# A change to a kernel

A Trainium2 kernel in raw Bass. Each change is traced through the code before it is run; then its result is given, and at the end why.

## The inputs

From the reference program:

~~~python
kernel_name = 'mk_macaron_d2_jaxref_r8_0a67de'
~~~

The reference program's inputs, by name, type and shape:

~~~text
L0_attn_hidden_states: float32 [16, 256, 256]
L0_attn_Wq: float32 [256, 1024]
L0_attn_Wk: float32 [256, 1024]
L0_attn_Wv: float32 [256, 2048]
L0_attn_Wg: float32 [256, 2048]
L0_attn_Ws: float32 [256, 1024]
L0_attn_Wo: float32 [2048, 256]
L0_attn_g_norm_weight: float32 [128]
L0_ffn_gate_w: float32 [64, 256]
L0_ffn_w_gate: float32 [64, 256, 128]
L0_ffn_w_up: float32 [64, 256, 128]
L0_ffn_w_down: float32 [64, 128, 256]
L1_attn_Wi: float32 [256, 256]
L1_attn_Wf: float32 [256, 256]
L1_attn_Wg: float32 [256, 256]
L1_attn_Wo: float32 [256, 256]
L1_attn_gnorm_w: float32 [256]
L1_ffn_lut: float32 [16]
L1_ffn_gate_idx: int32 [688, 256]
L1_ffn_up_idx: int32 [688, 256]
L1_ffn_down_idx: int32 [256, 688]
~~~

## The kernel

This version passes the check below. Parts that the changes do not touch are left out, as marked.

~~~python
import itertools
from contextlib import ExitStack
import concourse.bass as bass
from concourse import mybir
F32 = mybir.dt.float32
F32R = mybir.dt.float32r
U32 = mybir.dt.uint32
I32 = mybir.dt.int32
ALU = mybir.AluOpType
ACT = mybir.ActivationFunctionType
AX = mybir.AxisListType
P = 128
# ... lines 13 to 16 left out
NTILE = NTOK // P
E, F, CAP = 64, 128, 128
# ... lines 19 to 63 left out
def constants(nc, mem):
# ... lines 65 to 77 left out
    def make(pool):
# ... lines 79 to 105 left out
        nc.gpsimd.tensor_scalar(c["slot_half"][:, :], c["slot_col"][:, :], 0.5, None, ALU.add).then_inc(s_cut, 1)
        nc.gpsimd.tensor_scalar(c["slot_pad"][:, :], c["slot_col"][:, :], float(NTOK - P + 1), None, ALU.add).then_inc(s_cut, 1)
# ... lines 108 to 110 left out
def moe_router(nc, cst, tag, past, x_src, gate_w, rows, fresh, slot_tok, behind=(), make=None, late=()):
# ... lines 112 to 119 left out
    with ExitStack() as ctx:
# ... lines 121 to 190 left out
        with nc.Block(no_gpsimd_drain=True) as block:
# ... lines 192 to 274 left out
            def _(pool):
# ... lines 276 to 281 left out
                def scales(j):
# ... lines 283 to 287 left out
                    nc.gpsimd.tensor_scalar(ve[:, k, :], mv[:, k, :, 1], EPS, None, ALU.add).then_inc(shifted, 1)
# ... lines 289 to 306 left out
            def _(dve):
# ... lines 308 to 341 left out
                for j in range(NJ):
# ... lines 343 to 348 left out
                    nc.vector.reduce_sum(den[:, j % 2, :], ex[:, j % 2, :, :], axis=AX.X).then_inc(den_ok, 1)
# ... lines 350 to 358 left out
                nc.vector.tensor_tensor(out=passed[:, :], in0=total[:, :], in1=local[:, :, P + 1], op=ALU.add).then_inc(passed_ok, 1)
# ... lines 360 to 385 left out
                for signed in (by_four[:, 0:split, 1], by_four[:, :, 3]):
                    nc.vector.tensor_scalar(signed, signed, 0.5, float(P // 2), ALU.mult, ALU.add).then_inc(halved, 1)
                nc.vector.tensor_scalar(fill[:, :], tbase[:, :], 0.0, cst["slot_pad"][:, 0:1], ALU.is_equal, ALU.mult).then_inc(filled, 1)
                dve.wait_ge(halved, 2)
                nc.vector.scalar_tensor_tensor(out=tok[:, :], in0=count[:, :], scalar=-1.0, in1=tbase[:, :],
                                               op0=ALU.add, op1=ALU.add).then_inc(tokened, 1)
                dve.wait_ge(filled, 1)
                dve.wait_ge(tokened, 1)
                nc.vector.tensor_tensor(out=slot_tok[:, :], in0=tok[:, :], in1=fill[:, :], op=ALU.add).then_inc(tabled, 1)
# ... lines 395 to 444 left out
                pe.wait_ge(total_ok, 1)
                nc.tensor.matmul(psG[:, 0, 0:NG], cst["earlier"][:, :], total[:, :], start=True, stop=True).then_inc(lo_ps, 1)
                for k in range(4 * len(TRIPLES)):
                    ps, first, n, e4 = picked_bank(k)
                    pe.wait_ge(holds_ok, first + n)
                    pe.wait_ge(spread, max(first + n, GB * max(0, k - 2) if k < NB else 0))
                    if k >= NB:
                        pe.wait_ge(counted[by_sign(k - NB)], rank(k - NB) + 1)
                    own = slice(32 * e4, 32 * e4 + 32)
                    for r in range(n):
                        mm = nc.tensor.matmul(ps[:, r, :], holds[own, first + r, :], local[own, first + r, 0:P + 1], start=True, stop=True)
                    mm.then_inc(picked[by_sign(k)], 1)
        past.held.close()
    return mem
def as_source(piece):
    return piece["raw"].rearrange("p (c n) -> p c n", n=piece["src"].shape[2])
def moe_experts(nc, cst, tag, past, rows, w_gate, w_up, w_down, slot_tok, stream_a, stream_b, pool_dma, run, wide=None, scales_here=None, turns=None):
    U = 8
    V = 8
    W = 4
    AHEAD = 6
    with ExitStack() as ctx:
        mem = Mem(nc, ctx, tag)
        wg = mem.sb("wg", [P, V, DC, F])
        wu = mem.sb("wu", [P, V, DC, F])
        wd = mem.sb("wd", [P, V, D])
        xg = mem.sb("xg", [P, U, ROW])
        xgT = mem.sb("xgT", [P, 2, DC, CAP])
        sil = mem.sb("sil", [P, 2, CAP])
        hT = mem.sb("hT", [P, 2, CAP])
        y = mem.sb("y", [P, W, D])
        psX = [mem.ps(f"psX{u}", [P, DC, CAP]) for u in range(2)]
        psH = [mem.ps(f"psH{u}", [P, 2, CAP]) for u in range(2)]
        psY = [mem.ps(f"psY{u}", [P, D]) for u in range(2)]
        w_here = [mem.sem(f"w_here{k}") for k in range(V)]
        got, added = pool_dma
        got0, added0 = 16 * run * (E // U), 16 * run * (E // 2)
        down = mem.sem("down")
        turned, xgT_ok, hid, silued, gated, y_ok = (
            mem.sem2(n) for n in ("turned", "xgT_ok", "hid", "silued", "gated", "y_ok"))
        streams = [stream_a, stream_b]
        if wide:
            pieces, load_at = wide
            piece_high, piece_low = mem.sem("piece_high"), mem.sem("piece_low")
        else:
            pieces = []
        groups, loads = turns if turns else ([], [])
        if groups:
            psW = [mem.ps(f"psW{u}", [P, 4 * P]) for u in range(2)]
            raw_here, raw_turned, high_ok, left_ps = mem.sem("raw_here"), mem.sem("raw_turned"), mem.sem("high_ok"), mem.sem("left_ps")
        def group_at(e):
            k, r = divmod(e - 12, 3)
            return k if e >= 12 and r == 0 and k < len(groups) else None
        def group_of(k):
            high, low, srcs, row = groups[k]
            return high, low, srcs, psW[k % 2][row:row + high.shape[0], 0:high.shape[1]]
        def half_at(e):
            k, r = divmod(e - 8, 6)
            return 2 * k + r // 2 if e >= 8 and r in (0, 2) and k < len(pieces) else None
        def half_of(h):
            piece = pieces[h // 2]
            at = slice((h % 2) * (PIECE // 2), (h % 2 + 1) * (PIECE // 2))
            return piece["raw"][:, at], piece["high"][:, at], piece["low"][:, at], piece["scale"]
        wgv = w_gate.rearrange("e (c p) f -> e p c f", p=P)
        wuv = w_up.rearrange("e (c p) f -> e p c f", p=P)
        with nc.Block(no_gpsimd_drain=True) as block:
            @block.sync
            def _(sp):
                for e in range(E):
                    k = e % V
                    if e >= V:
                        sp.wait_ge(down, e - V + 1)
                    sp.dma_start(wg[:, k, :, :], wgv[e]).then_inc(w_here[k], 16)
                    sp.dma_start(wu[:, k, :, :], wuv[e]).then_inc(w_here[k], 16)
                    sp.dma_start(wd[:, k, :], w_down[e]).then_inc(w_here[k], 16)
                    if 2 <= e < 2 + len(loads):
                        sp.dma_start(*loads[e - 2]).then_inc(raw_here, 16)
            @block.gpsimd
            def _(pool):
                def fetch(e):
                    if e >= U:
                        pool.wait_ge(y_ok[e % 2], (e - U) // 2 + 1)
                    pool.indirect_dma_start(out=xg[:, e % U, :], out_offset=None, in_=rows,
                                            in_offset=bass.IndirectOffsetOnAxis(ap=slot_tok[:, e:e + 1], axis=0)).then_inc(got[e % U], 16)
                def scatter(e):
                    u = e % 2
                    pool.wait_ge(y_ok[u], e // 2 + 1)
                    if e >= 2:
                        pool.wait_ge(added[u], added0 + 16 * (e // 2))
                    pool.indirect_dma_start(out=streams[u], out_offset=bass.IndirectOffsetOnAxis(ap=slot_tok[:, e:e + 1], axis=0),
                                            in_=y[:, e % W, :], in_offset=None, compute_op=ALU.add).then_inc(added[u], 16)
                for e in range(AHEAD):
                    fetch(e)
                past.clear(pool)
                for e in range(E):
                    if e + AHEAD < E:
                        fetch(e + AHEAD)
                    scatter(e)
                for u in range(2):
                    pool.wait_ge(added[u], added0 + 16 * (E // 2))
            @block.tensor
            def _(pe):
                def rows_turned(e):
                    u, n = e % 2, e // 2
                    pe.wait_ge(got[e % U], got0 + 16 * (e // U) + 16)
                    if n > 0:
                        pe.wait_ge(xgT_ok[u], n)
                    for c in range(DC):
                        nc.tensor.transpose(psX[u][:, c, :], xg[:, e % U, c * P:(c + 1) * P], cst["ident"][:, :]).then_inc(turned[u], 1)
                def hidden(e):
                    u, n = e % 2, e // 2
                    pe.wait_ge(w_here[e % V], 48 * (e // V) + 48)
                    pe.wait_ge(xgT_ok[u], n + 1)
                    if n > 0:
                        pe.wait_ge(gated[u], n)
                    for g, w in enumerate((wg, wu)):
                        for c in range(DC):
                            mm = nc.tensor.matmul(psH[u][:, g, :], w[:, e % V, c, :], xgT[:, u, c, :],
                                                  start=(c == 0), stop=(c == DC - 1))
                        mm.then_inc(hid[u], 1)
                def result(e):
                    u, n = e % 2, e // 2
                    pe.wait_ge(gated[u], n + 1)
                    if n > 0:
                        pe.wait_ge(y_ok[u], n)
                    nc.tensor.matmul(psY[u][:, :], hT[:, u, :], wd[:, e % V, :], start=True, stop=True).then_inc(down, 1)
                def turn_group(k):
                    high, low, srcs, ps = group_of(k)
                    pe.wait_ge(raw_here, 16 * len(loads))
                    if k >= 2:
                        pe.wait_ge(left_ps, k - 1)
                    at = 0
                    for src in srcs:
                        rows, cols = src.shape
                        mm = nc.tensor.transpose(psW[k % 2][0:cols, at:at + rows], src, cst["ident"][0:rows, 0:rows])
                        at += rows
                    mm.then_inc(raw_turned, 1)
                rows_turned(0)
                for e in range(E):
                    if e + 1 < E:
                        rows_turned(e + 1)
                    hidden(e)
                    if e > 0:
                        result(e - 1)
                    if group_at(e) is not None:
                        turn_group(group_at(e))
                result(E - 1)
            @block.scalar
            def _(act):
                def high_part(h):
                    raw, high, low, scale = half_of(h)
                    act.wait_ge(pieces[h // 2]["here"], 16)
                    if scale is not None:
                        act.wait_ge(scales_here, 16 * 2)
                    nc.scalar.activation(high, raw, ACT.Copy, scale=1.0 if scale is None else scale).then_inc(piece_high, 1)
                def rows_out(e):
                    u, n = e % 2, e // 2
                    act.wait_ge(turned[u], 2 * n + 2)
                    if n > 0:
                        act.wait_ge(hid[u], 2 * n)
                    nc.scalar.activation(xgT[:, u, :, :], psX[u][:, :, :], ACT.Copy).then_inc(xgT_ok[u], 1)
                def group_high(k):
                    high, low, srcs, ps = group_of(k)
                    if low is not None:
                        act.wait_ge(raw_turned, k + 1)
                        nc.scalar.activation(high, ps, ACT.Copy).then_inc(high_ok, 1)
                rows_out(0)
# ... lines 612 to 627 left out
            def _(dve):
# ... lines 629 to 637 left out
                def weighted(e):
                    u, k = e % 2, e % U
# ... lines 640 to 671 left out
def attention(nc, cst, w, tag, past, stream_a, stream_b, x_out, second, zero_row, indices, looked_up):
# ... lines 673 to 677 left out
    with ExitStack() as ctx:
# ... lines 679 to 740 left out
        with nc.Block(no_gpsimd_drain=True) as block:
# ... lines 742 to 777 left out
            def _(pool):
                def add_stream(b):
                    pool.wait_ge(x_here, 32 * b + 32)
                    nc.gpsimd.tensor_tensor(out=xs, in0=xs, in1=xab[:, 1, :, :], op=ALU.add).then_inc(xs_ok, 1)
                def rstd_of_stream(b):
                    pool.wait_ge(moments, TT * b + TT)
                    nc.gpsimd.tensor_scalar(ve[:, :], mv[:, :, 1], EPS, None, ALU.add).then_inc(shifted, 1)
# ... lines 785 to 791 left out
                def look_up(b, codes):
                    for c in codes:
# ... lines 794 to 800 left out
                        else:
# ... lines 802 to 805 left out
                            nc.gpsimd.tensor_tensor(out=found[:, :, :], in0=found[:, :, :], in1=pick[:, :, :],
                                                    op=ALU.add).then_inc(looked, 1)
# ... lines 808 to 911 left out
            def _(dve):
# ... lines 913 to 934 left out
                def add_output(n):
# ... lines 936 to 939 left out
                    nc.vector.tensor_tensor(out=xacc[:, :, :].rearrange("p t d -> p (t d)"), in0=psC[0],
                                            in1=xacc[:, :, :].rearrange("p t d -> p (t d)"), op=ALU.add).then_inc(acc_ok, 1)
# ... lines 942 to 953 left out
                def gate(m, t):
                    dve.wait_ge(th_ok, TT * m + t + 1)
                    nc.vector.scalar_tensor_tensor(out=tg[:, t, :], in0=tg[:, t, :], scalar=1.0, in1=psA[(1 - m % 2) if t == 0 else m % 2],
                                                   op0=ALU.add, op1=ALU.mult).then_inc(tg_ok, 1)
# ... lines 958 to 960 left out
                def running_sum(m, a):
                    dve.wait_ge(et_ps, m + 1)
                    part = psC[1][:, a * T:(a + 1) * T]
                    nc.vector.tensor_tensor_scan(rz[:, a, :], cst["causal"][:, 1, 0:1].to_broadcast([P, T]), part, 0.0, ALU.mult, ALU.add).then_inc(scan_ok, 1)
# ... lines 965 to 967 left out
                def squares(n):
                    dve.wait_ge(sq_ok, TT * n + TT)
                    nc.vector.reduce_sum(ss[:, :], sq.rearrange("p (s v) -> p s v", v=DV), axis=AX.X).then_inc(ss_ok, 1)
                    dve.wait_ge(ss_ok, n + 1)
                    dve.wait_ge(es_ok, n + 1)
                    nc.vector.scalar_tensor_tensor(out=ms[:, :], in0=ss[:, :], scalar=4.0 / DV, in1=es[:, :],
                                                   op0=ALU.mult, op1=ALU.add).then_inc(ms_ok, 1)
# ... lines 975 to 985 left out
                for n in range(N):
# ... lines 987 to 994 left out
                    nc.vector.reduce_max(mxs[:, :], psC[1].rearrange("p (s m) -> p s m", m=M), axis=AX.X).then_inc(mx_ok, 1)
# ... lines 996 to 999 left out
                    nc.vector.reduce_sum(sm[:, :], ez, axis=AX.X).then_inc(sm_ok, 1)
# ... lines 1001 to 1036 left out
            def _(pe):
# ... lines 1038 to 1112 left out
                def state_of_slots(n):
                    for a in range(NH):
                        for p in range(2):
                            h, r = 2 * a + p, p * M
                            mm = nc.tensor.matmul(psS[r:r + M, a * DV:(a + 1) * DV], em[:, 0, h * M:(h + 1) * M],
                                                  v[:, n % 2, 0, h * DV:(h + 1) * DV], start=True, stop=True)
                    mm.then_inc(st_ps, 1)
                def scores_b(n):
                    pe.wait_ge(pzt_ok, n + 1)
                    pe.wait_ge(et_ok, n + 1)
                    pe.wait_ge(st_ok, n + 1)
                    pe.wait_ge(lnTl_ok, n // QPB + 1)
                    own_scores(emT, pzT, psB, bt_ps)
                def state_read(n, more):
                    if n > 0:
                        pe.wait_ge(otl_ok, NH * n)
                    for a in range(NH):
                        for p in range(2):
                            r = p * M
                            mm = nc.tensor.matmul(psD[:, p, (NH + a) * DV:(NH + a + 1) * DV], pzT[r:r + M, a, P:T], state[r:r + M, a, :],
                                                  start=(a == 0), stop=False, skip_group_check=True)
                    if more:
                        mm.then_inc(below_ps, 1)
                def slots_read(n):
                    if n > 1:
                        pe.wait_ge(acc_ok, n - 1)
                    pe.wait_ge(at_ok, 2 * n + 2)
                    pe.wait_ge(below_ok, 2 * n + 2)
                    for a in range(NH):
                        for t, j in ((0, 0), (1, 0), (1, 1)):
                            for p in range(2):
                                h, r = 2 * a + p, p * M
                                scores = at[:, p, a * TT + t, :] if t == j else below[:, p, a, :]
                                mm = nc.tensor.matmul(psC[0][r:r + M, a * T + t * P:a * T + (t + 1) * P], em[:, j, h * M:(h + 1) * M],
                                                      scores, start=(j == 0), stop=(j == t))
                    mm.then_inc(ok_ps, 1)
                def turn_back(n):
                    pe.wait_ge(okn_ok, n + 1)
                    pe.wait_ge(et_ok, n + 1)
                    for t in range(TT):
                        for a in range(NH):
                            mm = nc.tensor.transpose(psC[1][:, t * HQ * M + a * P:t * HQ * M + (a + 1) * P], okn[:, a, t * P:(t + 1) * P], ident)
                    mm.then_inc(okb_ps, 1)
                def turn_weights(n):
                    pe.wait_ge(pe_ok, n + 1)
                    for t in range(TT):
                        for a in range(NH):
                            mm = nc.tensor.transpose(psC[0][:, a * T + t * P:a * T + (t + 1) * P],
                                                     ez[:, t * HQ + 2 * a:t * HQ + 2 * a + 2, :].rearrange("p h m -> p (h m)"), ident)
                    mm.then_inc(ezt_ps, 1)
                def over_j(n):
                    if n + 1 < N:
                        pe.wait_ge(below_ok, 2 * n + 4)
                    for p in range(2):
                        pe.wait_ge(bt_ok, 2 * n + p + 1)
                        for a in range(NH):
                            for t in range(TT):
                                h = 2 * a + p
                                mm = nc.tensor.matmul(psD[:, p, (t * NH + a) * DV:(t * NH + a + 1) * DV], bt[:, p, a * TT + t, :],
                                                      v[:, n % 2, t, h * DV:(h + 1) * DV], start=False, stop=True, skip_group_check=True)
                    mm.then_inc(ov_ps, 1)
                def turn_output(n):
                    for a in range(NH):
                        pe.wait_ge(o2_ok, NH * n + a + 1)
                        for h in (2 * a, 2 * a + 1):
                            for t in range(TT):
                                mm = nc.tensor.transpose(psD[:, a, (h % 2) * T + t * P:(h % 2) * T + (t + 1) * P],
                                                         o2[:, t, h * DV:(h + 1) * DV], ident)
                        mm.then_inc(ot_ps, 1)
                def output(n):
                    pe.wait_ge(otl_ok, NH * n + NH)
                    for t in range(TT):
                        for h in range(HQ):
                            mm = split_matmul(nc, psC[0][:, t * D:(t + 1) * D], [oT[:, part, h, t * P:(t + 1) * P] for part in range(2)],
                                              [w["o"][part][:, n % QPB * HQ + h, :] for part in range(2)], h == 0, h == HQ - 1)
                    mm.then_inc(out_ps, 1)
                turn_stream(0)
                value(0, 0)
                slots(0)
                value(0, 1)
                query(0)
                key(0)
                turn_exps(0)
                scores_a(0)
                scores_below(0)
                gate(0, 0)
                gate(0, 1)
                for n in range(N):
                    ahead = n + 1 < N
                    slots_read(n)
                    state_of_slots(n)
                    if ahead:
                        value(n + 1, 0)
                        slots(n + 1)
                    turn_back(n)
                    if ahead:
                        value(n + 1, 1)
                        query(n + 1)
                    turn_weights(n)
                    if ahead:
                        turn_exps(n + 1)
                    if n > 0:
                        turn_output(n - 1)
                    if ahead:
                        key(n + 1)
                    scores_b(n)
                    if ahead:
                        scores_a(n + 1)
                        scores_below(n + 1)
                    state_read(n, ahead)
                    if n > 0:
                        output(n - 1)
                    over_j(n)
                    if ahead:
                        gate(n + 1, 0)
                        if (n + 1) % QPB == QPB - 1 and n + 2 < N:
                            turn_stream((n + 1) // QPB + 1)
                        gate(n + 1, 1)
                turn_output(N - 1)
                pe.wait_ge(acc_ok, N - 1)
                output(N - 1)
        past.held.close()
    return mem
def gate_up_groups(w_gu, wguT):
    groups = []
    for c in range(DC):
        cols = slice(c * P, (c + 1) * P)
        whole = [w_gu[k][:, f, cols] for k in range(2) for f in range(FT - 1)]
        tails = [w_gu[0][0:FLAST, FT - 1, cols], w_gu[1][0:UP_AT - FLAST, FT - 1, cols], w_gu[1][0:FLAST, FT - 1, cols]]
        for first in range(0, len(whole), 4):
            srcs = whole[first:first + 4]
            at, end = first * P, (first + len(srcs)) * P
            if end == TAIL:
                srcs, end = srcs + tails, GUW
            groups.append((wguT[:, 0, c, at:end], wguT[:, 1, c, at:end], srcs, 0))
    return groups
def down_groups(w_dn, wdT):
    groups = []
    for first in range(0, FT - 1, 2):
        fs = range(first, min(first + 2, FT - 1))
        srcs = [w_dn[:, c, f * P:(f + 1) * P] for f in fs for c in range(DC)]
        high, low = (wdT[:, part, fs.start:fs.stop, :].rearrange("p f d -> p (f d)") for part in range(2))
        groups.append((high, low, srcs, 0))
    tail = [w_dn[:, c, UPS:UPS + UP_AT + FLAST] for c in range(DC)]
    groups.append((wdT[0:UP_AT + FLAST, 0, FT - 1, :], wdT[0:UP_AT + FLAST, 1, FT - 1, :], tail, 0))
    return groups
def hgrn_groups(raw, whT, woT):
    groups = []
    for k in range(4):
        srcs = [raw[:, k, r, c * P:(c + 1) * P] for c in range(DC) for r in range(DC)]
        if k < 3:
            high, low = (whT[:, part, k, :, :].rearrange("p c d -> p (c d)") for part in range(2))
            groups.append((high, low, srcs, 0))
        else:
            groups.append((woT[:, :, :].rearrange("p c d -> p (c d)"), None, srcs, 0))
    return groups
def split_matmul(nc, out, lhs, rhs, first, last):
    nc.tensor.matmul(out, lhs[0], rhs[0], start=first, stop=False)
    nc.tensor.matmul(out, lhs[0], rhs[1], start=False, stop=False)
    return nc.tensor.matmul(out, lhs[1], rhs[0], start=False, stop=last)
def closing(nc, cst, tag, past, sources, x_out, wguT, wdT, whT, woT, norm_w):
    G = 4
    U = NTILE // G
    W = G * P
    SEQ = W // T
    with ExitStack() as ctx:
        mem = Mem(nc, ctx, tag)
        x1 = mem.sb("x1", [P, 2, G, D])
        xb = mem.sb("xb", [P, G, D])
        x2 = mem.sb("x2", [P, 2, G, D])
        x3 = mem.sb("x3", [P, 2, G, D])
        y = mem.sb("y", [P, G, D])
        bs = mem.sb("bs", [P, 3, G, 6])
        mv = mem.sb("mv", [P, 3, G, 2])
        ve = mem.sb("ve", [P, 3, G])
        rstd = mem.sb("rstd", [P, 3, G])
        ln = mem.sb("ln", [P, 3, G, D])
        lnT = mem.sb("lnT", [P, 3, 2, DC, W], F32R)
        sil = mem.sb("sil", [P, 2, 2, W])
        hs = mem.sb("hs", [P, 2, 2, W])
        hT = mem.sb("hT", [P, 2, FT, W], F32R)
        tf, ti, tg, gate, rest, ai, ag, o, osq, pT = (
            mem.sb(n, [P, DC, W]) for n in "tf ti tg gate rest ai ag o osq pT".split())
        nw = mem.sb("nw", [P, DC])
        nwh = mem.sb("nwh", [P, DC])
        ms = mem.sb("ms", [P, G])
        orstd = mem.sb("orstd", [P, G])
        pair = [[mem.ps(f"pair{k}{r}", [P, W]) for r in range(2)] for k in range(2)]
        psT = [mem.ps(f"psT{c}", [P, W]) for c in range(DC)]
        psY = [mem.ps(f"psY{k}", [P, 2 * D]) for k in range(2)]
        IN, MID, OUT = 0, 1, 2
        x_of = {IN: x1, MID: x2, OUT: x3}
        def sem3(name):
            return [mem.sem(f"{name}_{k}") for k in ("in", "mid", "out")]
        x_here, added, y_out, nw_here, nw_ok, tail_zero, osum_ok = (
            mem.sem(n) for n in "x_here added y_out nw_here nw_ok tail_zero osum_ok".split())
        x_first, first_ok = mem.sem2("x_first"), mem.sem("first_ok")
# ... lines 1310 to 1324 left out
        def unit(i, back):
            return i - back if 0 <= i - back < U else None
        def flat(a):
            return a.rearrange("p c t -> p (c t)")
        with nc.Block() as block:
            @block.sync
            def _(sp):
# ... lines 1332 to 1352 left out
                for i in range(U + 3):
                    if unit(i, 3) is not None:
                        store(unit(i, 3))
                    if i + 2 < U:
                        load(i + 2)
                sp.wait_ge(y_out, 16 * U)
            @block.gpsimd
            def _(pool):
                def add(m):
                    pool.wait_ge(x_here, 32 * m)
                    nc.gpsimd.tensor_tensor(out=x1[:, m % 2, :, :], in0=x1[:, m % 2, :, :], in1=xb[:, :, :], op=ALU.add).then_inc(added, 1)
                def norm(stage, m):
# ... lines 1365 to 1367 left out
                    nc.gpsimd.tensor_scalar(ve[:, stage, :], mv[:, stage, :, 1], EPS, None, ALU.add).then_inc(shifted[stage], 1)
# ... lines 1369 to 1371 left out
                def gates(m):
                    pool.wait_ge(tf_ok, DC * m + DC)
                    pool.wait_ge(o_ok, DC * SEQ * m)
                    nc.gpsimd.tensor_scalar(gate[:, :, :], tf[:, :, :], 0.5, 0.5, ALU.mult, ALU.add).then_inc(gate_ok, 1)
                    nc.gpsimd.tensor_scalar(rest[:, :, :], tf[:, :, :], -0.25, 0.25, ALU.mult, ALU.add).then_inc(rest_ok, 1)
# ... lines 1377 to 1380 left out
                def sum_of_squares(m):
                    pool.wait_ge(osq_ok, DC * m + DC)
                    nc.gpsimd.tensor_tensor(out=osq[:, 0, :], in0=osq[:, 0, :], in1=osq[:, 1, :], op=ALU.add).then_inc(osum_ok, 1)
# ... lines 1384 to 1392 left out
                for i in range(U + 2):
                    first, mid = unit(i, 0), unit(i, 1)
                    if i + 1 < U:
                        add(i + 1)
# ... lines 1397 to 1407 left out
            def _(act):
# ... lines 1409 to 1440 left out
                for i in range(U + 2):
# ... lines 1442 to 1458 left out
                    if i + 1 < U:
                        turned(IN, i + 1)
                    for f in range(FT):
                        if last is not None:
                            silu(OUT, last, f)
                            if f == 0:
                                act.wait_ge(down_ps[IN], 2 * min(i + 1, U))
# ... lines 1466 to 1470 left out
            def _(dve):
                def add_first():
                    for k in range(2):
                        half = slice(2 * k, 2 * k + 2)
                        dve.wait_ge(x_first[k], 32)
                        nc.vector.tensor_tensor(out=x1[:, 0, half, :], in0=x1[:, 0, half, :], in1=xb[:, half, :],
                                                op=ALU.add).then_inc(first_ok, 1)
# ... lines 1478 to 1517 left out
                def result(stage, m, k):
# ... lines 1519 to 1528 left out
                    nc.vector.scalar_tensor_tensor(out=out.rearrange("p g d -> p (g d)"), in0=psY[k], scalar=0.5,
                                                   in1=x_of[stage][:, m % 2, 2 * k:2 * k + 2, :].rearrange("p g d -> p (g d)"),
                                                   op0=ALU.mult, op1=ALU.add).then_inc(res_ok[stage], 1)
                def gate_inputs(m):
                    for k, t, a, ready, free, done in ((1, ti, ai, ti_ok, val_ok, ai_ok), (0, tg, ag, tg_ok, pT_ok, ag_ok)):
                        if m > 0:
                            dve.wait_ge(free, m if k == 1 else DC * m)
                        for c in range(DC):
                            dve.wait_ge(ready, DC * m + c + 1)
                            nc.vector.scalar_tensor_tensor(out=a[:, c, :], in0=t[:, c, :], scalar=1.0, in1=pair[k][c],
                                                           op0=ALU.add, op1=ALU.mult).then_inc(done, 1)
                def scans(m):
# ... lines 1541 to 1545 left out
                    for c in range(DC):
                        for b in range(SEQ):
                            at = slice(b * T, (b + 1) * T)
                            nc.vector.tensor_tensor_scan(o[:, c, at], gate[:, c, at], rest[:, c, at], 0.0, ALU.mult, ALU.add).then_inc(o_ok, 1)
# ... lines 1550 to 1557 left out
                def mean_square(m):
                    dve.wait_ge(ss_ps, m + 1)
                    nc.vector.tensor_scalar(ms[:, :], psT[0][:, 0:G], 1.0 / D, EPS, ALU.mult, ALU.add).then_inc(ms_ok, 1)
                def mixed(m, k):
# ... lines 1562 to 1564 left out
                    for g in (2 * k, 2 * k + 1):
                        dve.wait_ge(out_ps, 2 * m + g // 2 + 1)
                        nc.vector.scalar_tensor_tensor(out=x3[:, m % 2, g, :], in0=psY[g // 2][:, (g % 2) * D:(g % 2 + 1) * D],
                                                       scalar=orstd[:, g:g + 1], in1=x2[:, m % 2, g, :],
                                                       op0=ALU.mult, op1=ALU.add).then_inc(res_ok[MID], 1)
# ... lines 1570 to 1574 left out
                for i in range(U + 3):
                    first, mid, last, done = unit(i, 0), unit(i, 1), unit(i, 2), unit(i, 3)
                    for f in range(FT):
# ... lines 1578 to 1588 left out
                        if f == 3 and i + 1 < U:
# ... lines 1590 to 1592 left out
                    if i + 1 < U:
# ... lines 1594 to 1604 left out
                    if i + 1 < U:
# ... lines 1606 to 1624 left out
            def _(pe):
# ... lines 1626 to 1687 left out
                for i in range(U + 2):
                    first, mid, last = unit(i, 0), unit(i, 1), unit(i, 2)
                    mids, lasts = max(0, min(i - 1, U)), max(0, min(i - 2, U))
# ... lines 1691 to 1703 left out
                    if mid is not None:
                        pe.wait_ge(lnT_lo[MID], DC * mid + DC)
                        pe.wait_ge(h_ok[IN], FT * min(i + 1, U) - 1)
                        project(mid, 1, 0, f_ps)
                        pe.wait_ge(h_ok[IN], FT * min(i + 1, U))
# ... lines 1709 to 1716 left out
                    if i + 1 < U:
# ... lines 1718 to 1729 left out
                    if mid is not None:
                        pe.wait_ge(res_ok[IN], 2 * min(i + 1, U))
# ... lines 1732 to 1743 left out
def macaron(nc, x, Wq, Wk, Wv, Wg, Ws, Wo, g_norm, gate_w, w_gate, w_up, w_down,
# ... lines 1745 to 1752 left out
    with ExitStack() as ctx:
        mem = Mem(nc, ctx)
        slot_tok = mem.sb("slot_tok", [P, E], U32)
        pool_dma = [mem.sem(f"got{k}") for k in range(8)], mem.sem2("added")
        cst, make = constants(nc, mem)
        with ExitStack() as inner:
# ... lines 1759 to 1775 left out
            past = moe_router(nc, cst, "r1_", Mem(nc, ctx), x, gate_w, rows, (stream_a, stream_b), slot_tok,
# ... lines 1777 to 1781 left out
            past = moe_experts(nc, cst, "e1_", past, rows, w_gate, w_up, w_down, slot_tok, stream_a, stream_b, pool_dma, 0, (pieces, load_at), w["here"])
# ... lines 1783 to 1785 left out
        past = moe_router(nc, cst, "r2_", past, x_att[0:NTOK, :], gate_w, rows, None, slot_tok)
# ... lines 1787 to 1790 left out
        with ExitStack() as inner:
# ... lines 1792 to 1805 left out
            past = moe_experts(nc, cst, "e2_", past, rows, w_gate, w_up, w_down, slot_tok, x_att, stream_c, pool_dma, 1, turns=(groups, loads))
# ... lines 1807 to 1833 left out
~~~

## The check

Each version is built for the chip and then run in the instruction-level simulator with its race detector on. The run must end, and the outputs must be finite and agree with the reference within bounds. A version can fail by a data race, a semaphore race, a deadlock, NaN or inf, wrong values, a read of memory that it has not written, or a refusal by the build. The simulator fills memory that was never written with NaN and refuses most reads of bytes that still belong to an earlier tile.

## Change 1, to the kernel above

~~~diff
--- before.py
+++ after.py
@@ -525,7 +525,7 @@
                     if e >= U:
                         pool.wait_ge(y_ok[e % 2], (e - U) // 2 + 1)
                     pool.indirect_dma_start(out=xg[:, e % U, :], out_offset=None, in_=rows,
-                                            in_offset=bass.IndirectOffsetOnAxis(ap=slot_tok[:, e:e + 1], axis=0)).then_inc(got[e % U], 16)
+                                            in_offset=bass.IndirectOffsetOnAxis(ap=slot_tok[:, e:e + 1], axis=0), compute_op=ALU.add).then_inc(got[e % U], 16)
                 def scatter(e):
                     u = e % 2
                     pool.wait_ge(y_ok[u], e // 2 + 1)
~~~

### Trace

1. The diff has one hunk, in `fetch(e)` of `moe_experts`. The indirect DMA that gathers `rows` into `xg[:, e % U, :]` gains `compute_op=ALU.add`. Buffers touched: `xg` ([P, 8, ROW], SBUF), with `rows` as source and `slot_tok[:, e:e + 1]` as index. The semaphore `got[e % U]` still rises by 16. No wait, shape or index changes. `fetch` is used in both calls, tags `e1_` and `e2_`.

2. Is the operand legal? The DMA is issued by `nc.gpsimd`'s queue, and the Trainium skill's page "DMA: Bandwidth & Descriptors" ties per-element accumulate to SWDGE, which is GpSimd. `scatter` already uses `compute_op=ALU.add` on the same queue, though with its indirect side on the output. The same page speaks of accumulating DMAs, direct or indirect, into HBM or SBUF. `xg` comes from `mem.sb("xg", [P, U, ROW])` with no dtype and feeds a transpose against `cst["ident"]`; the add brings in no new operand. Nothing printed makes the build refuse it.

3. What does the instruction now do? It reads `xg[:, e % U, :]`, adds the gathered row and writes the sum. Before the change `xg` was only overwritten by this DMA. The destination is therefore a new read operand.

4. Who writes `xg` before the first such read? First trips: `for e in range(AHEAD): fetch(e)` gives e = 0..5, slots 0..5, with no wait because e < 8. Then e = 6 and 7 come from `fetch(e + AHEAD)` in loop trips 0 and 1, slots 6 and 7, also with no wait. The printed code holds no memset, copy or load into `xg`. The pool body issues only `fetch`, `past.clear` and `scatter`; the sync body loads `wg`, `wu`, `wd` and the `loads`; the tensor body only reads `xg`; the printed scalar helpers write `xgT` and piece or group operands. The omitted vector lines could not help the first fetches: this block's pool issues them immediately, and no wait stands between a clearing write and `fetch(0)`. The tensor itself is allocated inside this function, so no earlier phase can fill it under its name.

5. So `fetch(0)` reads bytes of `xg` that this tensor never wrote. They are either never written at all, which the simulator fills with NaN, or left by tensors of the router whose space was given back. The sizes that would tell which are partly in lines left out. Either way the sum is not the gathered row.

6. Does it matter downstream? `rows_turned(0)` waits for `got[0]` at got0 + 16, then transposes `xg[:, 0, c * P:(c + 1) * P]` into `psX[0]`. From there the data goes to `xgT`, then `psH`, `hT`, `psY` and `y`, and `scatter(0)` adds it to the stream. A stale value would be carried the whole way.

7. Middle trip, e = 8: `pool.wait_ge(y_ok[0], 1)`, slot 0. Is the new read ordered with the DMA of e = 0? `y_ok[0]` at 1 follows `result(0)`, which follows `gated[0]`, `hid[0]`, `xgT_ok[0]`, `turned[0]` and the PE wait on `got[0]`. The earlier write has landed, so the full-increment rule is kept and there is no race with it. But the slot still holds the row of expert 0, so the sum becomes row(0) + row(8) plus the initial bytes. Last trip, e = 63: slot 7 would hold eight gathered rows, from e = 7, 15, ..., 63, where only the last is wanted. Even with zeroed memory the values would be wrong from e = 8 on.

8. Do the semaphore counts still meet? `got[e % U]` rises by 16 per fetch, eight times per slot and run, and `got0` for run 1 is 16 * 8 = 128. Unchanged, so no deadlock and no new semaphore race. The destination indices of the gather are distinct partitions, so the warning on repeated destinations does not apply.

9. Weighing: two faults, both certain on every schedule. The one met first is in `fetch(0)` of `e1_`: an accumulate that reads `xg` before anything wrote it. The stale sum at e = 8 comes later. The first fault could be reported as a read of unwritten or foreign bytes, or as the NaN that fills such bytes; were the leftovers finite and accepted, wrong values would follow. The forecast names the read itself, with NaN as the nearest alternative.

Verdict before the run: it reads memory that it has not written, or goes out of bounds (chance of passing: 2 in 100).

### Result

The version read memory that it had not written, or went out of bounds.

~~~text
RuntimeError: Attempt to read data for sbuf tensor e1_xg (id: 73) accessed memory that's potentially conflicting with
  - r1_ex (line 40, 
~~~

## Trying a fix

Step 5 found this fault: the tensor named, `e1_xg` (id 73), is `xg` of the first `moe_experts` call, and some of its foreign bytes belong to the router's `r1_ex`. "line 40" belongs to `r1_ex`; the message is cut there. Step 7's stale sum needs the same zeroing before every fetch.

~~~diff
--- before.py
+++ after.py
@@ -481,4 +481,5 @@
         got0, added0 = 16 * run * (E // U), 16 * run * (E // 2)
         down = mem.sem("down")
+        zeroed = mem.sem("zeroed")
         turned, xgT_ok, hid, silued, gated, y_ok = (
             mem.sem2(n) for n in ("turned", "xgT_ok", "hid", "silued", "gated", "y_ok"))
@@ -525,4 +526,6 @@
                     if e >= U:
                         pool.wait_ge(y_ok[e % 2], (e - U) // 2 + 1)
+                    nc.gpsimd.memset(xg[:, e % U, :], 0.0).then_inc(zeroed, 1)
+                    pool.wait_ge(zeroed, e + 1)
                     pool.indirect_dma_start(out=xg[:, e % U, :], out_offset=None, in_=rows,
                                             in_offset=bass.IndirectOffsetOnAxis(ap=slot_tok[:, e:e + 1], axis=0), compute_op=ALU.add).then_inc(got[e % U], 16)
~~~

Each fetch now adds to zeros that Pool wrote over the whole slot, so no `r1_ex` bytes and no row of expert e - 8 enter the sum. The existing `y_ok` wait stands before the memset, and `zeroed` at e + 1 puts the DMA after it; the count ends at 64. The risks are one more semaphore per call, and left-out lines that read `xg` later than `y_ok` shows. The first eight memsets, like the original fetches, likely follow the router's last accesses. Chance of passing: 86 in 100.

The patched version passed the check.

The run bears out the cause: with each slot zeroed first, the gather finds neither router bytes nor the earlier row. It was not run on a chip. The patch cures the fault and keeps the accumulate, which now adds to zero, so each slot ends with the row that the plain gather would have put there. Every fetch now waits for its memset. No run tested the zeroing from e = 8 on alone. That the first memsets follow the router's last accesses was a guess at left-out lines. That no left-out line reads a slot of `xg` later than `y_ok` shows rests on lines not printed too.

## Why change 1 failed

The rule that decides is the checker's: most reads of bytes that still belong to an earlier tensor are refused, this one included. An accumulating DMA reads its destination, as the Trainium skill's page "DMA: Bandwidth & Descriptors" has it. Before the change the plain gather only overwrote the slot, so leftovers did no harm. A chip would be harmed too: the rows would be summed onto the bytes left in each slot, and from e = 8 also onto every row gathered into that slot before.

The trace in hindsight. The forecast was right. Steps 3 to 5 decided it and hold. Step 5 left open whether the bytes were unwritten or the router's; the message settles that. The dismissal of the left-out vector lines in step 4 rests on order, which the printed pool body supports.

The second fault, the sum onto the earlier row from e = 8, is real by the code, but no run showed it; the patched version lacks it, since the memset stands before every fetch.

To carry over. When a DMA gains an accumulate op, treat its destination as an input: find who writes those bytes before the first trip, and what a reused slot still holds on later trips.
